# A change to a kernel

A Trainium2 kernel in raw Bass. Each change is traced through the code before it is run; then its result is given, and at the end why.

## The inputs

From the reference program:

~~~python
kernel_name = 'mk_gnn_preln_d1_gnn_r8_7be8d4'
_drawn_inputs = setup_inputs
def setup_inputs(seed: int=0):
    np.random.seed(seed)
    _w = jnp.asarray
    def _rec_inputs():
        import jax
        import jax.numpy as jnp
        _gk = jax.random.key(seed)
        x = -0.0006008 + 1.001 * jax.random.normal(jax.random.fold_in(_gk, 1), (6250, 256), jnp.float32)
        _s = jax.random.randint(jax.random.fold_in(_gk, 2), (100000,), 0, 6250, jnp.int32)
        _d = jax.random.randint(jax.random.fold_in(_gk, 3), (100000,), 0, 6250, jnp.int32)
        _loop = jnp.arange(6250, dtype=jnp.int32)
        src = jnp.concatenate([_s, _d, _loop])
        dst = jnp.concatenate([_d, _s, _loop])
        _o = jnp.argsort(dst, stable=True)
        src = src[_o]
        dst = dst[_o]
        edge_attr_64 = 0.000151818 + 1.00006 * jax.random.normal(jax.random.fold_in(_gk, 12), (206250, 64), jnp.float32)
        return (x, src, dst, edge_attr_64)
    x, src, dst, edge_attr_64 = _rec_inputs()
    def _L0_gnn_setup():
        import jax, jax.numpy as jnp
        import numpy as np
        N_NODES = 1250
        N_EDGES = 40000
        HIDDEN = 256
        N_RBF = 64
        key = jax.random.key(seed)
        k = jax.random.split(key, 8)
        h = jax.random.normal(k[0], (N_NODES, HIDDEN), dtype=jnp.float32)
        i = jax.random.randint(k[1], (N_EDGES,), 0, N_NODES)
        j = jax.random.randint(k[2], (N_EDGES,), 0, N_NODES)
        rbf = jax.random.normal(k[3], (N_EDGES, N_RBF), dtype=jnp.float32)
        s1 = 1.0 / np.sqrt(HIDDEN + N_RBF)
        s2 = 1.0 / np.sqrt(HIDDEN)
        W1 = jax.random.uniform(k[4], (HIDDEN + N_RBF, HIDDEN), minval=-s1, maxval=s1, dtype=jnp.float32)
        b1 = jax.random.uniform(k[5], (HIDDEN,), minval=-s1, maxval=s1, dtype=jnp.float32)
        W2 = jax.random.uniform(k[6], (HIDDEN, HIDDEN), minval=-s2, maxval=s2, dtype=jnp.float32)
        b2 = jax.random.uniform(k[7], (HIDDEN,), minval=-s2, maxval=s2, dtype=jnp.float32)
        return {'h': h, 'i': i, 'j': j, 'rbf': rbf, 'W1': W1, 'b1': b1, 'W2': W2, 'b2': b2}
    _L0_gnn_all = _L0_gnn_setup()
    _L0_gnn_in = {k: v for k, v in _L0_gnn_all.items() if k in ('W1', 'b1', 'W2', 'b2')}
    del _L0_gnn_all
    return {'x': x, 'src': src, 'dst': dst, 'edge_attr_64': edge_attr_64, 'L0_gnn_W1': _L0_gnn_in['W1'], 'L0_gnn_b1': _L0_gnn_in['b1'], 'L0_gnn_W2': _L0_gnn_in['W2'], 'L0_gnn_b2': _L0_gnn_in['b2']}
def setup_inputs(seed=0):
    import zlib
    import numpy as np
    out = dict(_drawn_inputs(seed))
    spreads = {}
    factors = {}
    for name, (base, spread) in spreads.items():
        noise = np.random.default_rng([zlib.crc32(name.encode()), seed]).standard_normal(out[name].shape)
        drawn = base * np.exp(spread * noise) if base else spread * noise
        out[name] = jnp.asarray(drawn.astype(out[name].dtype))
    for name, factor in factors.items():
        out[name] = (out[name] * factor).astype(out[name].dtype)
    return out
~~~

## The kernel

This version passes the check below. Parts that the changes do not touch are left out, as marked.

~~~python
import concourse.bass as bass
from concourse import mybir
from contextlib import ExitStack
P = 128
def gnn_layer_kernel(nc, x, src, dst, rbf, w1, b1, w2, b2, out):
    F32, I32, BF16 = mybir.dt.float32, mybir.dt.int32, mybir.dt.bfloat16
    ALU, ACT, AX = mybir.AluOpType, mybir.ActivationFunctionType, mybir.AxisListType
    ds = bass.ds
    N, C = x.shape
    E, R = rbf.shape
    KC = C // P
    NB = -(-N // P)
    NF = N // P
    NR = N - NF * P
    CB = 7
    EPS = 1e-5
    G = 4
    GE = G * P
    GROUPS = -(-E // GE)
    LAST = GROUPS - 1
    OLD = GROUPS * GE - E
    GT = -(-GROUPS // P)
    GL = GROUPS - (GT - 1) * P
    WN = P - R
    assert NR > 0 and NB % CB == 0 and NB % 2 == 1 and GROUPS % 2 == 1 and 0 < OLD < GE
    K = 4
    assert K == G
    W = C + 4
    Q = 8
    QB = P // Q
    V = W + Q
    NT = (NB + 1) * P
    ZR = NT // P // 2
    FAR = 2 * P
    p_dram = nc.dram_tensor("p_rows", (NB * P, C), F32).ap()
    tables = [nc.dram_tensor(f"table{k}", (NT, W), F32).ap() for k in range(K)]
    ends_dram = nc.dram_tensor("ends", (GT * P, 2), F32).ap()
    halves_dram = nc.dram_tensor("src_halves", (GT * P, 2, GE), BF16).ap()
# ... lines 39 to 41 left out
    with ctx:
        def sb(name, shape, dt=F32):
            return ctx.enter_context(nc.sbuf_tensor(name, shape, dt))
        def ps(name, shape, dt=F32):
            return ctx.enter_context(nc.psum_tensor(name, shape, dt))
        def sem(name):
            return ctx.enter_context(nc.semaphore(name))
        def sems(name, n):
            return [sem(f"{name}{i}") for i in range(n)]
        ident = sb("ident", [P, P])
        ones2 = sb("ones2", [2, P], BF16)
        w1a = sb("w1a", [P, KC, C])
        w2s = sb("w2s", [P, KC, C])
        b1b = sb("b1b", [P, C])
        b2b = sb("b2b", [P, C])
        zero = sb("zero", [P, ZR * W])
        bits = sb("bits", [P, Q])
        belowf = sb("belowf", [P, Q])
        below = sb("below", [P, Q], I32)
# ... lines 61 to 67 left out
        mom = sb("mom", [P, 4, NB])
        rstd = sb("rstd", [P, NB])
        nmr = sb("nmr", [P, NB])
        hs = sb("hs", [P, 2, C])
        hT = sb("hT", [P, 2, KC, P])
        prow = sb("prow", [P, 2, C])
        src_rows = sb("src_rows", [P, GT, GE], I32)
        dst_rows = sb("dst_rows", [P, GT, GE], I32)
        src_f = sb("src_f", [P, GT, GE])
# ... lines 77 to 101 left out
        shifted = sb("shifted", [P, G])
        rows = sb("rows", [P, 2, G], I32)
        dst_index = sb("dst_index", [P, 2, G], I32)
        slots = 2 * G * C
        assert 2 * slots + 2 * K * W <= ZR * W
        gathered_rows = zero[:, 0:slots].rearrange("p (s j c) -> p s j c", s=2, j=G)
        pre = zero[:, slots:2 * slots].rearrange("p (s j c) -> p s j c", s=2, j=G)
        tabs = zero[:, 2 * slots:2 * slots + 2 * K * W].rearrange("p (s k w) -> p s k w", s=2, k=K)
        pair = sb("pair", [P, 2, K // 2, W])
        cnt = sb("cnt", [P, 2, 1])
        sT, base, outs = hT, hs, prow
        ps_t = ps("ps_t", [P, G, P])
        ps_b = ps("ps_b", [P, G, P])
        ps_z = ps("ps_z", [P, G, C])
        ps_s = ps("ps_s", [P, G, 512])
        consts_in, consts_done, pool_step = sem("consts_in"), sem("consts_done"), sem("pool_step")
        pool_turn, sp_turn, dve_step, dve_misc = sem("pool_turn"), sem("sp_turn"), sem("dve_step"), sem("dve_misc")
        zero_ready, tables_zero, pad_ready = sem("zero_ready"), sem("tables_zero"), sem("pad_ready")
        rows_clear, ends_in, ends_ready, ends_out = sem("rows_clear"), sem("ends_in"), sem("ends_ready"), sem("ends_out")
        spans_in, general_ready, halves_ready, halves_out = (
            sem("spans_in"), sem("general_ready"), sem("halves_ready"), sem("halves_out"))
        line_ready, cols_ps, cols_sb = sem("line_ready"), sem("cols_ps"), sem("cols_sb")
        x_in, stats_ready = sem("x_in"), sem("stats_ready")
        var_ready, std_ready, norm_ready = sem("var_ready"), sem("std_ready"), sem("norm_ready")
        h_ready, h_added, hT_ps, hT_sb = sem("h_ready"), sem("h_added"), sem("hT_ps"), sem("hT_sb")
        p_ps, p_sb, p_out = sem("p_ps"), sem("p_sb"), sems("p_out", 2)
        rbf_in, window_in, line_in = sems("rbf_in", 2), sems("window_in", 2), sems("line_in", 2)
        onehot_ready, lhs_ps, lhs_sb = sem("onehot_ready"), sem("lhs_ps"), sem("lhs_sb")
        z_ps, silu_ready, bcast_ps, same_ready = sem("z_ps"), sem("silu_ready"), sem("bcast_ps"), sem("same_ready")
        sums_ps, sums_sb, lead_step, rows_ready = sem("sums_ps"), sem("sums_sb"), sem("lead_step"), sem("rows_ready")
        scattered = sems("scattered", K)
        index_ready, gathered, pre_ready = sem("index_ready"), sems("gathered", 2), sem("pre_ready")
        tabs_in, out_done = sems("tabs_in", 2), sems("out_done", 2)
        pair_ready, sT_ps, sT_sb, agg_ps = sem("pair_ready"), sem("sT_ps"), sem("sT_sb"), sem("agg_ps")
        cnt_ready, base_ready, out_ready = sem("cnt_ready"), sem("base_ready"), sem("out_ready")
        block = ctx.enter_context(nc.Block())
        def over_blocks(eng, step):
            step(0, 0, 0, P, True)
            step(1, 0, 1, P, True)
            with eng.Fori(1, NF // 2) as q:
                step(q * 2, q, 0, P, False)
                step(q * 2 + 1, q, 1, P, False)
            step(NB - 1, NF // 2, 0, NR, False)
        def over_turns(eng, turn):
            turn(0, 0, 0)
            turn(1, 0, 1)
            with eng.Fori(1, LAST // 2 - 1) as q:
                turn(q * 2, q, 0)
                turn(q * 2 + 1, q, 1)
            for t in range(LAST - 2, LAST + 2):
                turn(t, t // 2, t % 2)
        def known(t):
            return isinstance(t, int)
        def exists(g):
            return not known(g) or 0 <= g <= LAST
        def before(g):
            return not known(g) or g >= 2
        @block.sync
        def _(sp):
            sp.wait_ge(rows_clear, 2)
            full = (GT - 1) * P
# ... lines 163 to 178 left out
            sp.dma_start(all_ends[:, :, :].rearrange("p g k -> p (g k)"),
                         ends_dram.rearrange("g k -> (g k)").partition_broadcast(P)).then_inc(spans_in, 16)
            sp.wait_ge(halves_ready, 2)
            sp.dma_start(halves_dram.rearrange("(t r) h c -> r t h c", r=P), halves[:, :, :, :]).then_inc(halves_out, 16)
            def store_p(b, q, s, n, first):
                sp.wait_ge(p_sb, b + 1)
                sp.sem_inc(sp_turn)
                sp.dma_start(p_dram[ds(b * P, P), :], prow[:, s, :]).then_inc(p_out[s], 16)
            over_blocks(sp, store_p)
            sp.wait_ge(halves_out, 16)
            sp.wait_ge(p_out[0], 16 * (NB // 2 + 1))
            sp.wait_ge(p_out[1], 16 * (NB // 2))
            sp.wait_ge(line_ready, 1)
            def load_rbf(g, q, s):
                if before(g):
                    sp.wait_ge(lhs_ps, g - 1)
                    sp.sem_inc(sp_turn)
                r = rbf_last if known(g) and g == LAST else rbf_groups[ds(g, 1)].rearrange("a p j r -> (a p) j r")
                sp.dma_start(feats[:, s, :, 0:R], r).then_inc(rbf_in[s], 16)
            def load_window(g, q, s):
                if before(g):
                    sp.wait_ge(z_ps, g - 1)
                    sp.sem_inc(sp_turn)
                first = sp.value_load(base_words[0:1, ds(g, 1)], min_val=0, max_val=NB * P - WN)
                sp.dma_start(rhs[R:P, s, :], p_dram[ds(first, WN), :]).then_inc(window_in[s], 16)
            def load_line(g, q, s):
                if before(g):
                    sp.wait_ge(bcast_ps, g - 1)
                    sp.sem_inc(sp_turn)
                sp.dma_start(src_line[:, s, :], halves_dram[ds(g, 1)].rearrange("a h c -> (a h) c")
                             ).then_inc(line_in[s], 16)
            def loads(t, q, s):
                if known(t) and t == 0:
                    load_rbf(0, 0, 0)
                if exists(t + 1):
                    load_rbf(t + 1, q + s, 1 - s)
                if exists(t):
                    load_window(t, q, s)
                    load_line(t, q, s)
            over_turns(sp, loads)
            for k in range(K):
                sp.wait_ge(scattered[k], 16 * GROUPS)
            def load_tables(b, q, s, n, first):
                if not first:
                    sp.wait_ge(pair_ready, b - 1)
                    sp.sem_inc(sp_turn)
                for k in range(K):
                    sp.dma_start(tabs[:, s, k, :], tables[k][ds(b * P, P), :]).then_inc(tabs_in[s], 16)
            over_blocks(sp, load_tables)
        @block.gpsimd
        def _(pool):
            steps = [0]
            def step(ins):
                steps[0] += 1
                ins.then_inc(pool_step, 1)
                pool.wait_ge(pool_step, steps[0])
# ... lines 235 to 265 left out
            for s in range(2):
                pool.memset(act_rows[:, s, :, C + 1:W], 0.0)
                pool.memset(act_rows[:, s, :, C:C + 1], 1.0)
                for j in range(G):
                    last = pool.tensor_copy(act_rows[:, s, j, W:V], bits[:, :])
            last.then_inc(consts_done, 1)
            def add_h(b, q, s, n, first):
                pool.wait_ge(h_ready, b + 1)
                pool.tensor_tensor(xh[:, ds(b, 1), :].rearrange("p a c -> p (a c)"),
                                   xh[:, ds(b, 1), :].rearrange("p a c -> p (a c)"), hs[:, s, :],
                                   ALU.add).then_inc(h_added, 1)
            over_blocks(pool, add_h)
            def scatter(g, q, s):
                pool.wait_ge(rows_ready, g + 1)
                pool.sem_inc(pool_turn)
                for j in range(G):
                    if not (known(g) and g == 0):
                        pool.wait_ge(scattered[j], 16 * g)
                        pool.sem_inc(pool_turn)
                    pool.indirect_dma_start(tables[j][:, :], bass.IndirectOffsetOnAxis(rows[:, s, j:j + 1], 0),
                                            sums[:, s, j, 0:W], None, compute_op=ALU.add
                                            ).then_inc(scattered[j], 16)
            def gather(g, q, s):
                pool.wait_ge(index_ready, g + 1)
                if before(g):
                    pool.sem_inc(pool_turn)
                    pool.wait_ge(pre_ready, g - 1)
                pool.sem_inc(pool_turn)
                for j in range(G):
                    pool.indirect_dma_start(gathered_rows[:, s, j, :], None, p_dram[:, :],
                                            bass.IndirectOffsetOnAxis(dst_index[:, s, j:j + 1], 0)
                                            ).then_inc(gathered[s], 16)
            pool.wait_ge(tables_zero, 16 * K * NT // (ZR * P))
            pool.wait_ge(p_out[0], 16 * (NB // 2 + 1))
            pool.wait_ge(p_out[1], 16 * (NB // 2))
            pool.wait_ge(general_ready, 1)
            flag = pool.value_load(general[0:1, 0:1], min_val=0, max_val=1)
            with pool.If(flag):
                def with_gather(t, q, s):
                    if exists(t):
                        gather(t, q, s)
                    if exists(t - 1):
                        scatter(t - 1, q - 1 + s, 1 - s)
                over_turns(pool, with_gather)
            with pool.Else():
                def scatter_only(t, q, s):
                    if exists(t - 1):
                        scatter(t - 1, q - 1 + s, 1 - s)
                over_turns(pool, scatter_only)
            def store(b, q, s, n, first):
                pool.wait_ge(out_ready, b + 1)
                pool.dma_start(out[ds(b * P, n), :], outs[0:n, s, :]).then_inc(out_done[s], 16)
            over_blocks(pool, store)
            pool.wait_ge(out_done[0], 16 * (NB // 2 + 1))
            pool.wait_ge(out_done[1], 16 * (NB // 2))
        @block.scalar
        def _(act):
            for a, b in ((w1a[:, :, :], w1[0:C, :].rearrange("(k p) c -> p k c", p=P)),
                         (rhs[0:R, 0, :], w1[C:C + R, :]), (rhs[0:R, 1, :], w1[C:C + R, :]),
                         (w2s[:, :, :], w2.rearrange("(k p) c -> p k c", p=P)),
                         (b1b[:, :], b1.partition_broadcast(P)), (b2b[:, :], b2.partition_broadcast(P))):
                act.dma_start(a, b).then_inc(consts_in, 16)
            act.wait_ge(x_in, 16 * (NB // CB + 1))
            act.wait_ge(zero_ready, 1)
            for k in range(K):
                for lo in range(0, NT, ZR * P):
                    act.dma_start(tables[k][lo:lo + ZR * P, :].rearrange("(p r) w -> p (r w)", p=P),
                                  zero[:, :]).then_inc(tables_zero, 16)
            act.wait_ge(var_ready, 1)
            act.activation(rstd[:, :], mom[:, 3, :], ACT.Sqrt).then_inc(std_ready, 1)
            act.wait_ge(norm_ready, 1)
            def make_h(b, q, s, n, first):
                if not first:
                    act.wait_ge(hT_ps, b - 1)
                    act.wait_ge(h_added, b - 1)
                bb = ds(b, 1)
                act.activation(hs[:, s, :], xh[:, bb, :].rearrange("p a c -> p (a c)"), ACT.Relu,
                               bias=nmr[:, bb], scale=rstd[:, bb]).then_inc(h_ready, 1)
            over_blocks(act, make_h)
            def copy_lhs(g, q, s):
                act.wait_ge(lhs_ps, g + 1)
                if before(g):
                    act.wait_ge(z_ps, g - 1)
                act.activation(lhs[:, s, :], ps_t[:, :, :].rearrange("p a b -> p (a b)"),
                               ACT.Copy).then_inc(lhs_sb, 1)
            def silu(g, q, s, gathers):
                act.wait_ge(pre_ready if gathers else z_ps, g + 1)
                if before(g):
                    act.wait_ge(sums_ps, 2 * g - 2)
                act.activation(act_rows[:, s, :, 0:C], pre[:, s, :, :] if gathers else ps_z[:, :, :],
                               ACT.Silu).then_inc(silu_ready, 1)
            def turns(gathers):
                def turn(t, q, s):
                    if known(t) and t == 0:
                        copy_lhs(0, 0, 0)
                    if exists(t + 1):
                        copy_lhs(t + 1, q + s, 1 - s)
                    if exists(t):
                        silu(t, q, s, gathers)
                over_turns(act, turn)
            act.wait_ge(consts_done, 2)
            act.wait_ge(general_ready, 1)
            flag = act.value_load(general[0:1, 0:1], min_val=0, max_val=1)
            with act.If(flag):
                turns(True)
            with act.Else():
                turns(False)
            def copy_sT(b, q, s, n, first):
                act.wait_ge(sT_ps, b + 1)
                if not first:
                    act.wait_ge(agg_ps, b - 1)
                act.activation(sT[:, s, :, :], ps_t[:, 2 * s:2 * s + 2, :], ACT.Copy).then_inc(sT_sb, 1)
            over_blocks(act, copy_sT)
        @block.tensor
        def _(pe):
            pe.wait_ge(consts_done, 1)
            pe.wait_ge(consts_in, 16 * 6)
            for n, (rows_, t) in enumerate([(r, t) for r in (src_f, dst_f) for t in range(GT)]):
# ... lines 384 to 388 left out
                for j in range(G):
                    last = pe.transpose(bank[:, j, :], rows_[:, t, :].rearrange("r (p j) -> r j p", j=G)[:, j, :],
                                        ident[:, :])
                last.then_inc(cols_ps, 1)
            def node(b, q, s, n, first):
                pe.wait_ge(h_ready, b + 1)
                if not first:
                    pe.wait_ge(hT_sb, b - 1)
                for k in range(KC):
                    last = pe.transpose(ps_s[:, s, k * P:(k + 1) * P], hs[:, s, k * P:(k + 1) * P], ident[:, :])
                last.then_inc(hT_ps, 1)
                pe.wait_ge(hT_sb, b + 1)
                if not first:
                    pe.wait_ge(p_sb, b - 1)
                for k in range(KC):
                    last = pe.matmul(ps_s[:, 2 + s, 0:C], hT[:, s, k, :], w1a[:, k, :],
                                     start=(k == 0), stop=(k == KC - 1))
                last.then_inc(p_ps, 1)
            over_blocks(pe, node)
            pe.wait_ge(p_sb, NB)
            pe.wait_ge(cols_sb, 2 * GT)
            pe.wait_ge(consts_done, 2)
            def transpose(g, q, s):
                pe.wait_ge(rbf_in[s], 16 * (q + 1))
                pe.wait_ge(onehot_ready, g + 1)
                if not (known(g) and g == 0):
                    pe.wait_ge(lhs_sb, g)
                for j in range(G):
                    last = pe.transpose(ps_t[:, j, :], feats[:, s, j, :], ident[:, :])
                last.then_inc(lhs_ps, 1)
            def product(g, q, s):
                pe.wait_ge(lhs_sb, g + 1)
                pe.wait_ge(window_in[s], 16 * (q + 1))
                if not (known(g) and g == 0):
                    pe.wait_ge(silu_ready, g)
                for j in range(G):
                    last = pe.matmul(ps_z[:, j, :], lhs[:, s, j * P:(j + 1) * P], rhs[:, s, :],
                                     start=True, stop=True)
                last.then_inc(z_ps, 1)
            def broadcast(g, q, s):
                pe.wait_ge(line_in[s], 16 * (q + 1))
                if not (known(g) and g == 0):
                    pe.wait_ge(same_ready, g)
                pe.matmul(ps_b[:, :, :].rearrange("p a b -> p (a b)"), ones2[:, :], src_line[:, s, :],
                          start=True, stop=True).then_inc(bcast_ps, 1)
# ... lines 434 to 443 left out
            def turn(t, q, s):
                if known(t) and t == 0:
                    transpose(0, 0, 0)
                if exists(t + 1):
                    transpose(t + 1, q + s, 1 - s)
                if exists(t):
                    product(t, q, s)
                    broadcast(t, q, s)
                if exists(t - 1):
                    sum_same(t - 1, q - 1 + s, 1 - s)
            over_turns(pe, turn)
            pe.wait_ge(sums_sb, 2 * GROUPS)
            def finish(b, q, s, n, first):
                pe.wait_ge(pair_ready, b + 1)
                if not first:
                    pe.wait_ge(sT_sb, b - 1)
                for k in range(KC):
                    for i in range(K // 2):
                        last = pe.matmul(ps_t[:, 2 * s + k, :], pair[:, s, i, k * P:(k + 1) * P], ident[:, :],
                                         start=(i == 0), stop=(i == K // 2 - 1))
                last.then_inc(sT_ps, 1)
                pe.wait_ge(sT_sb, b + 1)
                if not first:
                    pe.wait_ge(out_ready, b - 1)
                for k in range(KC):
                    last = pe.matmul(ps_s[:, s, 0:C], sT[:, s, k, :], w2s[:, k, :],
                                     start=(k == 0), stop=(k == KC - 1))
                last.then_inc(agg_ps, 1)
            over_blocks(pe, finish)
        @block.vector
        def _(dve):
            steps = [0]
            def chain(ins):
                steps[0] += 1
                ins.then_inc(dve_step, 1)
                dve.wait_ge(dve_step, steps[0])
# ... lines 480 to 541 left out
            dve.scalar_tensor_tensor(out=nmr[:, :], in0=mom[:, 0, :], scalar=-0.5, in1=rstd[:, :],
                                     op0=ALU.mult, op1=ALU.mult).then_inc(norm_ready, 1)
            dve.wait_ge(consts_in, 16 * 6)
            def node(b, q, s, n, first):
                dve.wait_ge(hT_ps, b + 1)
                if not first:
                    dve.wait_ge(p_ps, b - 1)
                dve.tensor_copy(hT[:, s, :, :].rearrange("p k n -> p (k n)"),
                                ps_s[:, s, 0:C]).then_inc(hT_sb, 1)
                dve.wait_ge(p_ps, b + 1)
                if not first:
                    dve.wait_ge(p_out[s], 16 * q)
                dve.tensor_tensor(prow[:, s, :], ps_s[:, 2 + s, 0:C], b1b[:, :], ALU.add).then_inc(p_sb, 1)
            over_blocks(dve, node)
            dve.wait_ge(consts_done, 2)
            def onehot(g, q, s):
                if before(g):
                    dve.wait_ge(lhs_ps, g - 1)
                dve.tensor_tensor(feats[:, s, :, R:R + WN],
                                  window_col[:, :].unsqueeze(1).to_broadcast([P, G, WN]),
                                  dst_cols[:, ds(g * G, G)].unsqueeze(2).to_broadcast([P, G, WN]),
                                  ALU.is_equal).then_inc(onehot_ready, 1)
            def equal_src(g, q, s):
                dve.wait_ge(bcast_ps, g + 1)
                if before(g):
                    dve.wait_ge(sums_ps, 2 * g - 2)
                dve.tensor_tensor(same[:, s, :, :], ps_b[:, :, :],
                                  src_cols[:, ds(g * G, G)].unsqueeze(2).to_broadcast([P, G, P]),
                                  ALU.is_equal).then_inc(same_ready, 1)
            def copy_sums(g, q, s):
                if before(g):
                    for k in range(K):
                        dve.wait_ge(scattered[k], 16 * (g - 1))
                for i in range(2):
                    dve.wait_ge(sums_ps, 2 * g + i + 1)
                    dve.tensor_copy(sums[:, s, 2 * i:2 * i + 2, :],
                                    ps_s[:, 2 * i:2 * i + 2, 0:V]).then_inc(sums_sb, 1)
            def leading_rows(g, q, s):
                def link(ins, n):
                    ins.then_inc(lead_step, 1)
                    dve.wait_ge(lead_step, 4 * g + n)
# ... lines 583 to 590 left out
            def index(g, q, s):
                dve.tensor_scalar(dst_index[:, s, :], dst_cols[:, ds(g * G, G)], float(-FAR), None,
                                  ALU.add).then_inc(index_ready, 1)
            def add_gathered(g, q, s):
                dve.wait_ge(gathered[s], 16 * G * (q + 1))
                dve.wait_ge(z_ps, g + 1)
                if before(g):
                    dve.wait_ge(silu_ready, g - 1)
                dve.tensor_tensor(pre[:, s, :, :], ps_z[:, :, :], gathered_rows[:, s, :, :],
                                  ALU.add).then_inc(pre_ready, 1)
            def turns(gathers):
                def turn(t, q, s):
                    if known(t) and t == 0:
                        onehot(0, 0, 0)
                        onehot(1, 0, 1)
                        if gathers:
                            index(0, 0, 0)
                    if gathers and exists(t + 1):
                        index(t + 1, q + s, 1 - s)
                    if exists(t + 2):
                        onehot(t + 2, q + 1, s)
                    if exists(t):
                        equal_src(t, q, s)
                    if exists(t - 1):
                        copy_sums(t - 1, q - 1 + s, 1 - s)
                        leading_rows(t - 1, q - 1 + s, 1 - s)
                    if gathers and exists(t):
                        add_gathered(t, q, s)
                over_turns(dve, turn)
            flag = dve.value_load(general[0:1, 0:1], min_val=0, max_val=1)
            with dve.If(flag):
                turns(True)
            with dve.Else():
                turns(False)
            dve.wait_ge(h_added, NB)
            def finish(b, q, s, n, first):
                dve.wait_ge(tabs_in[s], 16 * K * (q + 1))
                if not first:
                    dve.wait_ge(sT_ps, b - 1)
                dve.tensor_tensor(pair[:, s, :, :], tabs[:, s, 0:K // 2, :], tabs[:, s, K // 2:K, :],
                                  ALU.add).then_inc(pair_ready, 1)
                dve.wait_ge(pair_ready, b + 1)
                dve.tensor_tensor(cnt[:, s, :], pair[:, s, 0, C:C + 1], pair[:, s, 1, C:C + 1],
                                  ALU.add).then_inc(cnt_ready, 1)
                dve.wait_ge(cnt_ready, b + 1)
                dve.scalar_tensor_tensor(out=base[:, s, :], in0=b2b[:, :], scalar=cnt[:, s, :],
                                         in1=xh[:, ds(b, 1), :].rearrange("p a c -> p (a c)"),
                                         op0=ALU.mult, op1=ALU.add).then_inc(base_ready, 1)
                dve.wait_ge(base_ready, b + 1)
                dve.wait_ge(agg_ps, b + 1)
                if not first:
                    dve.wait_ge(out_done[s], 16 * q)
                dve.tensor_tensor(outs[:, s, :], ps_s[:, s, 0:C], base[:, s, :], ALU.add).then_inc(out_ready, 1)
            over_blocks(dve, finish)
_INS = ['x', 'src', 'dst', 'edge_attr_64', 'L0_gnn_W1', 'L0_gnn_b1', 'L0_gnn_W2', 'L0_gnn_b2']
_OUTS = [((6250, 256), 'float32')]
def kernel(**inputs):
# ... lines 648 to 653 left out
    for name in _INS:
        a = _np.ascontiguousarray(inputs[name])
        arrays[f"in_{name}_dram"] = a
        args.append(nc.dram_tensor(f"in_{name}_dram", a.shape, _mybir.dt.from_np(a.dtype), kind="ExternalInput").ap())
    for i, (shape, dtype) in enumerate(_OUTS):
        dt = _mybir.dt.from_np(_np.dtype(dtype))
        args.append(nc.dram_tensor(f"out_{i}_dram", shape, dt, kind="ExternalOutput").ap())
# ... lines 661 to 664 left out
~~~

## The check

Each version is built for the chip and then run in the instruction-level simulator with its race detector on. The run must end, and the outputs must be finite and agree with the reference within bounds. A version can fail by a data race, a semaphore race, a deadlock, NaN or inf, wrong values, a read of memory that it has not written, or a refusal by the build. The simulator fills memory that was never written with NaN and refuses most reads of bytes that still belong to an earlier tile. The race detector takes semaphore waits and drains, with what follows from them, as order. Queue order serves between TensorE's matmuls and transposes, except in the row-tile case below; on another engine it does not order a compute instruction's write after an earlier compute instruction's read, whatever the distance. It also counts as data races, when nothing orders them, two engines on one PSUM bank and 32-partition quadrant, reads included; two matmuls from different row tiles of one tiling mode into one bank and quadrant; and two Pool instructions in which different Q7 cores both read or both write the same 16 partitions, the cores being counted from each operand's start partition. A wait on an engine's compute instruction covers its earlier compute instructions. Most reads of SBUF or PSUM bytes last written under another tensor's name are refused, padding included.

## Change 1, to the kernel above

~~~diff
--- before.py
+++ after.py
@@ -30,7 +30,9 @@
     QB = P // Q
     V = W + Q
     NT = (NB + 1) * P
-    ZR = NT // P // 2
+    ZR = NT // P // 5
+    assert ZR * P * 5 == NT
+    U = 4
     FAR = 2 * P
     p_dram = nc.dram_tensor("p_rows", (NB * P, C), F32).ap()
     tables = [nc.dram_tensor(f"table{k}", (NT, W), F32).ap() for k in range(K)]
@@ -54,7 +56,8 @@
         w2s = sb("w2s", [P, KC, C])
         b1b = sb("b1b", [P, C])
         b2b = sb("b2b", [P, C])
-        zero = sb("zero", [P, ZR * W])
+        area = sb("area", [P, max(4 * G * C, U * K * W, ZR * W)])
+        zero = area[:, 0:ZR * W]
         bits = sb("bits", [P, Q])
         belowf = sb("belowf", [P, Q])
         below = sb("below", [P, Q], I32)
@@ -68,9 +71,9 @@
         mom = sb("mom", [P, 4, NB])
         rstd = sb("rstd", [P, NB])
         nmr = sb("nmr", [P, NB])
-        hs = sb("hs", [P, 2, C])
-        hT = sb("hT", [P, 2, KC, P])
-        prow = sb("prow", [P, 2, C])
+        hs = sb("hs", [P, U, C])
+        hT = sb("hT", [P, U, KC, P])
+        prow = sb("prow", [P, U, C])
         src_rows = sb("src_rows", [P, GT, GE], I32)
         dst_rows = sb("dst_rows", [P, GT, GE], I32)
         src_f = sb("src_f", [P, GT, GE])
@@ -102,14 +105,12 @@
         shifted = sb("shifted", [P, G])
         rows = sb("rows", [P, 2, G], I32)
         dst_index = sb("dst_index", [P, 2, G], I32)
-        slots = 2 * G * C
-        assert 2 * slots + 2 * K * W <= ZR * W
-        gathered_rows = zero[:, 0:slots].rearrange("p (s j c) -> p s j c", s=2, j=G)
-        pre = zero[:, slots:2 * slots].rearrange("p (s j c) -> p s j c", s=2, j=G)
-        tabs = zero[:, 2 * slots:2 * slots + 2 * K * W].rearrange("p (s k w) -> p s k w", s=2, k=K)
-        pair = sb("pair", [P, 2, K // 2, W])
-        cnt = sb("cnt", [P, 2, 1])
-        sT, base, outs = hT, hs, prow
+        gathered_rows = area[:, 0:2 * G * C].rearrange("p (s j c) -> p s j c", s=2, j=G)
+        pre = area[:, 2 * G * C:4 * G * C].rearrange("p (s j c) -> p s j c", s=2, j=G)
+        tabs = area[:, 0:U * K * W].rearrange("p (s k w) -> p s k w", s=U, k=K)
+        pair = sb("pair", [P, U, K // 2, W])
+        cnt = sb("cnt", [P, U, 1])
+        base = hs
         ps_t = ps("ps_t", [P, G, P])
         ps_b = ps("ps_b", [P, G, P])
         ps_z = ps("ps_z", [P, G, C])
@@ -124,38 +125,45 @@
         x_in, stats_ready = sem("x_in"), sem("stats_ready")
         var_ready, std_ready, norm_ready = sem("var_ready"), sem("std_ready"), sem("norm_ready")
         h_ready, h_added, hT_ps, hT_sb = sem("h_ready"), sem("h_added"), sem("hT_ps"), sem("hT_sb")
-        p_ps, p_sb, p_out = sem("p_ps"), sem("p_sb"), sems("p_out", 2)
+        p_ps, p_sb, p_out = sem("p_ps"), sem("p_sb"), sems("p_out", U)
         rbf_in, window_in, line_in = sems("rbf_in", 2), sems("window_in", 2), sems("line_in", 2)
         onehot_ready, lhs_ps, lhs_sb = sem("onehot_ready"), sem("lhs_ps"), sem("lhs_sb")
         z_ps, silu_ready, bcast_ps, same_ready = sem("z_ps"), sem("silu_ready"), sem("bcast_ps"), sem("same_ready")
         sums_ps, sums_sb, lead_step, rows_ready = sem("sums_ps"), sem("sums_sb"), sem("lead_step"), sem("rows_ready")
         scattered = sems("scattered", K)
         index_ready, gathered, pre_ready = sem("index_ready"), sems("gathered", 2), sem("pre_ready")
-        tabs_in, out_done = sems("tabs_in", 2), sems("out_done", 2)
+        tabs_in, out_done = sems("tabs_in", U), sems("out_done", U)
         pair_ready, sT_ps, sT_sb, agg_ps = sem("pair_ready"), sem("sT_ps"), sem("sT_sb"), sem("agg_ps")
         cnt_ready, base_ready, out_ready = sem("cnt_ready"), sem("base_ready"), sem("out_ready")
         block = ctx.enter_context(nc.Block())
-        def over_blocks(eng, step):
-            step(0, 0, 0, P, True)
-            step(1, 0, 1, P, True)
-            with eng.Fori(1, NF // 2) as q:
-                step(q * 2, q, 0, P, False)
-                step(q * 2 + 1, q, 1, P, False)
-            step(NB - 1, NF // 2, 0, NR, False)
+        def over(eng, turn, n, whole, end):
+            for t in range(n):
+                turn(t, 0, t)
+            with eng.Fori(1, whole // n) as q:
+                for s in range(n):
+                    turn(q * n + s, q, s)
+            for t in range(whole // n * n, end):
+                turn(t, t // n, t % n)
+        def over_blocks(eng, turn, behind=0):
+            over(eng, turn, U, NF, NB + behind)
         def over_turns(eng, turn):
-            turn(0, 0, 0)
-            turn(1, 0, 1)
-            with eng.Fori(1, LAST // 2 - 1) as q:
-                turn(q * 2, q, 0)
-                turn(q * 2 + 1, q, 1)
-            for t in range(LAST - 2, LAST + 2):
-                turn(t, t // 2, t % 2)
+            over(eng, turn, 2, LAST - 2, LAST + 2)
         def known(t):
             return isinstance(t, int)
-        def exists(g):
-            return not known(g) or 0 <= g <= LAST
+        def stage(do, n, count, t, q, s, d, *more):
+            if not known(t) or 0 <= t + d < count:
+                do(t + d, q + (s + d) // n, (s + d) % n, *more)
+        def block_stage(do, t, q, s, d=0):
+            stage(do, U, NB, t, q, s, d)
+        def group_stage(do, t, q, s, d, *more):
+            stage(do, 2, GROUPS, t, q, s, d, *more)
         def before(g):
             return not known(g) or g >= 2
+        def refills(b):
+            return not known(b) or b >= U
+        def rows_of(b):
+            return NR if known(b) and b == NB - 1 else P
+        PER_SLOT = [len(range(s, NB, U)) for s in range(U)]
         @block.sync
         def _(sp):
             sp.wait_ge(rows_clear, 2)
@@ -180,14 +188,14 @@
                          ends_dram.rearrange("g k -> (g k)").partition_broadcast(P)).then_inc(spans_in, 16)
             sp.wait_ge(halves_ready, 2)
             sp.dma_start(halves_dram.rearrange("(t r) h c -> r t h c", r=P), halves[:, :, :, :]).then_inc(halves_out, 16)
-            def store_p(b, q, s, n, first):
+            def store_p(b, q, s):
                 sp.wait_ge(p_sb, b + 1)
                 sp.sem_inc(sp_turn)
                 sp.dma_start(p_dram[ds(b * P, P), :], prow[:, s, :]).then_inc(p_out[s], 16)
             over_blocks(sp, store_p)
             sp.wait_ge(halves_out, 16)
-            sp.wait_ge(p_out[0], 16 * (NB // 2 + 1))
-            sp.wait_ge(p_out[1], 16 * (NB // 2))
+            for s in range(U):
+                sp.wait_ge(p_out[s], 16 * PER_SLOT[s])
             sp.wait_ge(line_ready, 1)
             def load_rbf(g, q, s):
                 if before(g):
@@ -210,17 +218,15 @@
             def loads(t, q, s):
                 if known(t) and t == 0:
                     load_rbf(0, 0, 0)
-                if exists(t + 1):
-                    load_rbf(t + 1, q + s, 1 - s)
-                if exists(t):
-                    load_window(t, q, s)
-                    load_line(t, q, s)
+                group_stage(load_rbf, t, q, s, 1)
+                group_stage(load_window, t, q, s, 0)
+                group_stage(load_line, t, q, s, 0)
             over_turns(sp, loads)
             for k in range(K):
                 sp.wait_ge(scattered[k], 16 * GROUPS)
-            def load_tables(b, q, s, n, first):
-                if not first:
-                    sp.wait_ge(pair_ready, b - 1)
+            def load_tables(b, q, s):
+                if refills(b):
+                    sp.wait_ge(pair_ready, b - U + 1)
                     sp.sem_inc(sp_turn)
                 for k in range(K):
                     sp.dma_start(tabs[:, s, k, :], tables[k][ds(b * P, P), :]).then_inc(tabs_in[s], 16)
@@ -269,7 +275,7 @@
                 for j in range(G):
                     last = pool.tensor_copy(act_rows[:, s, j, W:V], bits[:, :])
             last.then_inc(consts_done, 1)
-            def add_h(b, q, s, n, first):
+            def add_h(b, q, s):
                 pool.wait_ge(h_ready, b + 1)
                 pool.tensor_tensor(xh[:, ds(b, 1), :].rearrange("p a c -> p (a c)"),
                                    xh[:, ds(b, 1), :].rearrange("p a c -> p (a c)"), hs[:, s, :],
@@ -296,28 +302,26 @@
                                             bass.IndirectOffsetOnAxis(dst_index[:, s, j:j + 1], 0)
                                             ).then_inc(gathered[s], 16)
             pool.wait_ge(tables_zero, 16 * K * NT // (ZR * P))
-            pool.wait_ge(p_out[0], 16 * (NB // 2 + 1))
-            pool.wait_ge(p_out[1], 16 * (NB // 2))
+            for s in range(U):
+                pool.wait_ge(p_out[s], 16 * PER_SLOT[s])
             pool.wait_ge(general_ready, 1)
             flag = pool.value_load(general[0:1, 0:1], min_val=0, max_val=1)
             with pool.If(flag):
                 def with_gather(t, q, s):
-                    if exists(t):
-                        gather(t, q, s)
-                    if exists(t - 1):
-                        scatter(t - 1, q - 1 + s, 1 - s)
+                    group_stage(gather, t, q, s, 0)
+                    group_stage(scatter, t, q, s, -1)
                 over_turns(pool, with_gather)
             with pool.Else():
                 def scatter_only(t, q, s):
-                    if exists(t - 1):
-                        scatter(t - 1, q - 1 + s, 1 - s)
+                    group_stage(scatter, t, q, s, -1)
                 over_turns(pool, scatter_only)
-            def store(b, q, s, n, first):
+            def store(b, q, s):
                 pool.wait_ge(out_ready, b + 1)
-                pool.dma_start(out[ds(b * P, n), :], outs[0:n, s, :]).then_inc(out_done[s], 16)
+                n = rows_of(b)
+                pool.dma_start(out[ds(b * P, n), :], prow[0:n, s, :]).then_inc(out_done[s], 16)
             over_blocks(pool, store)
-            pool.wait_ge(out_done[0], 16 * (NB // 2 + 1))
-            pool.wait_ge(out_done[1], 16 * (NB // 2))
+            for s in range(U):
+                pool.wait_ge(out_done[s], 16 * PER_SLOT[s])
         @block.scalar
         def _(act):
             for a, b in ((w1a[:, :, :], w1[0:C, :].rearrange("(k p) c -> p k c", p=P)),
@@ -325,7 +329,7 @@
                          (w2s[:, :, :], w2.rearrange("(k p) c -> p k c", p=P)),
                          (b1b[:, :], b1.partition_broadcast(P)), (b2b[:, :], b2.partition_broadcast(P))):
                 act.dma_start(a, b).then_inc(consts_in, 16)
-            act.wait_ge(x_in, 16 * (NB // CB + 1))
+            act.wait_ge(spans_in, 16)
             act.wait_ge(zero_ready, 1)
             for k in range(K):
                 for lo in range(0, NT, ZR * P):
@@ -334,14 +338,23 @@
             act.wait_ge(var_ready, 1)
             act.activation(rstd[:, :], mom[:, 3, :], ACT.Sqrt).then_inc(std_ready, 1)
             act.wait_ge(norm_ready, 1)
-            def make_h(b, q, s, n, first):
-                if not first:
-                    act.wait_ge(hT_ps, b - 1)
-                    act.wait_ge(h_added, b - 1)
+            def make_h(b, q, s):
+                if refills(b):
+                    act.wait_ge(hT_ps, b - U + 1)
+                    act.wait_ge(h_added, b - U + 1)
                 bb = ds(b, 1)
                 act.activation(hs[:, s, :], xh[:, bb, :].rearrange("p a c -> p (a c)"), ACT.Relu,
                                bias=nmr[:, bb], scale=rstd[:, bb]).then_inc(h_ready, 1)
-            over_blocks(act, make_h)
+            def copy_hT(b, q, s):
+                act.wait_ge(hT_ps, b + 1)
+                if refills(b):
+                    act.wait_ge(p_ps, b - U + 1)
+                act.activation(hT[:, s, :, :].rearrange("p k n -> p (k n)"), ps_s[:, s, 0:C],
+                               ACT.Copy).then_inc(hT_sb, 1)
+            def node(t, q, s):
+                block_stage(make_h, t, q, s)
+                block_stage(copy_hT, t, q, s, -1)
+            over_blocks(act, node, 1)
             def copy_lhs(g, q, s):
                 act.wait_ge(lhs_ps, g + 1)
                 if before(g):
@@ -358,10 +371,8 @@
                 def turn(t, q, s):
                     if known(t) and t == 0:
                         copy_lhs(0, 0, 0)
-                    if exists(t + 1):
-                        copy_lhs(t + 1, q + s, 1 - s)
-                    if exists(t):
-                        silu(t, q, s, gathers)
+                    group_stage(copy_lhs, t, q, s, 1)
+                    group_stage(silu, t, q, s, 0, gathers)
                 over_turns(act, turn)
             act.wait_ge(consts_done, 2)
             act.wait_ge(general_ready, 1)
@@ -370,11 +381,12 @@
                 turns(True)
             with act.Else():
                 turns(False)
-            def copy_sT(b, q, s, n, first):
+            def copy_sT(b, q, s):
                 act.wait_ge(sT_ps, b + 1)
-                if not first:
-                    act.wait_ge(agg_ps, b - 1)
-                act.activation(sT[:, s, :, :], ps_t[:, 2 * s:2 * s + 2, :], ACT.Copy).then_inc(sT_sb, 1)
+                if refills(b):
+                    act.wait_ge(agg_ps, b - U + 1)
+                act.activation(hT[:, s, :, :].rearrange("p k n -> p (k n)"), ps_s[:, s, 0:C],
+                               ACT.Copy).then_inc(sT_sb, 1)
             over_blocks(act, copy_sT)
         @block.tensor
         def _(pe):
@@ -390,21 +402,25 @@
                     last = pe.transpose(bank[:, j, :], rows_[:, t, :].rearrange("r (p j) -> r j p", j=G)[:, j, :],
                                         ident[:, :])
                 last.then_inc(cols_ps, 1)
-            def node(b, q, s, n, first):
+            def transpose_h(b, q, s):
                 pe.wait_ge(h_ready, b + 1)
-                if not first:
-                    pe.wait_ge(hT_sb, b - 1)
+                if refills(b):
+                    pe.wait_ge(hT_sb, b - U + 1)
                 for k in range(KC):
                     last = pe.transpose(ps_s[:, s, k * P:(k + 1) * P], hs[:, s, k * P:(k + 1) * P], ident[:, :])
                 last.then_inc(hT_ps, 1)
+            def product_h(b, q, s):
                 pe.wait_ge(hT_sb, b + 1)
-                if not first:
-                    pe.wait_ge(p_sb, b - 1)
+                if refills(b):
+                    pe.wait_ge(p_sb, b - U + 1)
                 for k in range(KC):
-                    last = pe.matmul(ps_s[:, 2 + s, 0:C], hT[:, s, k, :], w1a[:, k, :],
+                    last = pe.matmul(ps_s[:, s, C:2 * C], hT[:, s, k, :], w1a[:, k, :],
                                      start=(k == 0), stop=(k == KC - 1))
                 last.then_inc(p_ps, 1)
-            over_blocks(pe, node)
+            def node(t, q, s):
+                block_stage(transpose_h, t, q, s)
+                block_stage(product_h, t, q, s, -1)
+            over_blocks(pe, node, 1)
             pe.wait_ge(p_sb, NB)
             pe.wait_ge(cols_sb, 2 * GT)
             pe.wait_ge(consts_done, 2)
@@ -444,32 +460,33 @@
             def turn(t, q, s):
                 if known(t) and t == 0:
                     transpose(0, 0, 0)
-                if exists(t + 1):
-                    transpose(t + 1, q + s, 1 - s)
-                if exists(t):
-                    product(t, q, s)
-                    broadcast(t, q, s)
-                if exists(t - 1):
-                    sum_same(t - 1, q - 1 + s, 1 - s)
+                group_stage(transpose, t, q, s, 1)
+                group_stage(product, t, q, s, 0)
+                group_stage(broadcast, t, q, s, 0)
+                group_stage(sum_same, t, q, s, -1)
             over_turns(pe, turn)
             pe.wait_ge(sums_sb, 2 * GROUPS)
-            def finish(b, q, s, n, first):
+            def transpose_sums(b, q, s):
                 pe.wait_ge(pair_ready, b + 1)
-                if not first:
-                    pe.wait_ge(sT_sb, b - 1)
+                if refills(b):
+                    pe.wait_ge(sT_sb, b - U + 1)
                 for k in range(KC):
                     for i in range(K // 2):
-                        last = pe.matmul(ps_t[:, 2 * s + k, :], pair[:, s, i, k * P:(k + 1) * P], ident[:, :],
-                                         start=(i == 0), stop=(i == K // 2 - 1))
+                        last = pe.matmul(ps_s[:, s, k * P:(k + 1) * P], pair[:, s, i, k * P:(k + 1) * P],
+                                         ident[:, :], start=(i == 0), stop=(i == K // 2 - 1))
                 last.then_inc(sT_ps, 1)
+            def product_sums(b, q, s):
                 pe.wait_ge(sT_sb, b + 1)
-                if not first:
-                    pe.wait_ge(out_ready, b - 1)
+                if refills(b):
+                    pe.wait_ge(out_ready, b - U + 1)
                 for k in range(KC):
-                    last = pe.matmul(ps_s[:, s, 0:C], sT[:, s, k, :], w2s[:, k, :],
+                    last = pe.matmul(ps_s[:, s, C:2 * C], hT[:, s, k, :], w2s[:, k, :],
                                      start=(k == 0), stop=(k == KC - 1))
                 last.then_inc(agg_ps, 1)
-            over_blocks(pe, finish)
+            def finish(t, q, s):
+                block_stage(transpose_sums, t, q, s)
+                block_stage(product_sums, t, q, s, -1)
+            over_blocks(pe, finish, 1)
         @block.vector
         def _(dve):
             steps = [0]
@@ -542,17 +559,12 @@
             dve.scalar_tensor_tensor(out=nmr[:, :], in0=mom[:, 0, :], scalar=-0.5, in1=rstd[:, :],
                                      op0=ALU.mult, op1=ALU.mult).then_inc(norm_ready, 1)
             dve.wait_ge(consts_in, 16 * 6)
-            def node(b, q, s, n, first):
-                dve.wait_ge(hT_ps, b + 1)
-                if not first:
-                    dve.wait_ge(p_ps, b - 1)
-                dve.tensor_copy(hT[:, s, :, :].rearrange("p k n -> p (k n)"),
-                                ps_s[:, s, 0:C]).then_inc(hT_sb, 1)
+            def add_b1(b, q, s):
                 dve.wait_ge(p_ps, b + 1)
-                if not first:
+                if refills(b):
                     dve.wait_ge(p_out[s], 16 * q)
-                dve.tensor_tensor(prow[:, s, :], ps_s[:, 2 + s, 0:C], b1b[:, :], ALU.add).then_inc(p_sb, 1)
-            over_blocks(dve, node)
+                dve.tensor_tensor(prow[:, s, :], ps_s[:, s, C:2 * C], b1b[:, :], ALU.add).then_inc(p_sb, 1)
+            over_blocks(dve, add_b1)
             dve.wait_ge(consts_done, 2)
             def onehot(g, q, s):
                 if before(g):
@@ -569,10 +581,10 @@
                                   src_cols[:, ds(g * G, G)].unsqueeze(2).to_broadcast([P, G, P]),
                                   ALU.is_equal).then_inc(same_ready, 1)
             def copy_sums(g, q, s):
-                if before(g):
-                    for k in range(K):
-                        dve.wait_ge(scattered[k], 16 * (g - 1))
                 for i in range(2):
+                    if before(g):
+                        dve.wait_ge(scattered[2 * i], 16 * (g - 1))
+                        dve.wait_ge(scattered[2 * i + 1], 16 * (g - 1))
                     dve.wait_ge(sums_ps, 2 * g + i + 1)
                     dve.tensor_copy(sums[:, s, 2 * i:2 * i + 2, :],
                                     ps_s[:, 2 * i:2 * i + 2, 0:V]).then_inc(sums_sb, 1)
@@ -605,17 +617,14 @@
                         onehot(1, 0, 1)
                         if gathers:
                             index(0, 0, 0)
-                    if gathers and exists(t + 1):
-                        index(t + 1, q + s, 1 - s)
-                    if exists(t + 2):
-                        onehot(t + 2, q + 1, s)
-                    if exists(t):
-                        equal_src(t, q, s)
-                    if exists(t - 1):
-                        copy_sums(t - 1, q - 1 + s, 1 - s)
-                        leading_rows(t - 1, q - 1 + s, 1 - s)
-                    if gathers and exists(t):
-                        add_gathered(t, q, s)
+                    if gathers:
+                        group_stage(index, t, q, s, 1)
+                    group_stage(onehot, t, q, s, 2)
+                    group_stage(equal_src, t, q, s, 0)
+                    group_stage(copy_sums, t, q, s, -1)
+                    group_stage(leading_rows, t, q, s, -1)
+                    if gathers:
+                        group_stage(add_gathered, t, q, s, 0)
                 over_turns(dve, turn)
             flag = dve.value_load(general[0:1, 0:1], min_val=0, max_val=1)
             with dve.If(flag):
@@ -623,25 +632,31 @@
             with dve.Else():
                 turns(False)
             dve.wait_ge(h_added, NB)
-            def finish(b, q, s, n, first):
+            def add_tables(b, q, s):
                 dve.wait_ge(tabs_in[s], 16 * K * (q + 1))
-                if not first:
-                    dve.wait_ge(sT_ps, b - 1)
+                if refills(b):
+                    dve.wait_ge(sT_ps, b - U + 1)
                 dve.tensor_tensor(pair[:, s, :, :], tabs[:, s, 0:K // 2, :], tabs[:, s, K // 2:K, :],
                                   ALU.add).then_inc(pair_ready, 1)
                 dve.wait_ge(pair_ready, b + 1)
                 dve.tensor_tensor(cnt[:, s, :], pair[:, s, 0, C:C + 1], pair[:, s, 1, C:C + 1],
                                   ALU.add).then_inc(cnt_ready, 1)
+            def add_b2(b, q, s):
                 dve.wait_ge(cnt_ready, b + 1)
                 dve.scalar_tensor_tensor(out=base[:, s, :], in0=b2b[:, :], scalar=cnt[:, s, :],
                                          in1=xh[:, ds(b, 1), :].rearrange("p a c -> p (a c)"),
                                          op0=ALU.mult, op1=ALU.add).then_inc(base_ready, 1)
+            def add_up(b, q, s):
                 dve.wait_ge(base_ready, b + 1)
                 dve.wait_ge(agg_ps, b + 1)
-                if not first:
+                if refills(b):
                     dve.wait_ge(out_done[s], 16 * q)
-                dve.tensor_tensor(outs[:, s, :], ps_s[:, s, 0:C], base[:, s, :], ALU.add).then_inc(out_ready, 1)
-            over_blocks(dve, finish)
+                dve.tensor_tensor(prow[:, s, :], ps_s[:, s, C:2 * C], base[:, s, :], ALU.add).then_inc(out_ready, 1)
+            def finish(t, q, s):
+                block_stage(add_tables, t, q, s)
+                block_stage(add_b2, t, q, s, -1)
+                block_stage(add_up, t, q, s, -2)
+            over_blocks(dve, finish, 2)
 _INS = ['x', 'src', 'dst', 'edge_attr_64', 'L0_gnn_W1', 'L0_gnn_b1', 'L0_gnn_W2', 'L0_gnn_b2']
 _OUTS = [((6250, 256), 'float32')]
 def kernel(**inputs):
~~~

### Trace

1. The diff, hunk by hunk.
- `ZR` goes from 25 to 10 and `U = 4` is added.
- `area` replaces `zero`, which becomes a view of it.
- `hs`, `hT`, `prow`, `pair`, `cnt`, `tabs` get 4 slots. `tabs` moves to offset 0 of `area`, over `gathered_rows` and `pre`.
- `p_out`, `tabs_in`, `out_done` become 4 semaphores each.
- `over`, `stage`, `refills`, `rows_of`, `PER_SLOT` replace the loop helpers.
- SP: `store_p`, `loads`, `load_tables` are rewritten on the helpers.
- Pool: `add_h`, the turns and `store` likewise.
- ACT: `x_in` wait becomes `spans_in`; `copy_hT` moves here from DVE; `copy_sT` reads `ps_s[:, s, 0:C]`.
- PE: `transpose_h` and `transpose_sums` write `ps_s[:, s, 0:C]`; `product_h` and `product_sums` write `ps_s[:, s, C:2*C]`, one turn behind.
- DVE: `add_b1`; `copy_sums` waits split by half; `finish` split into three stages.

2. Constants. N=6250, NB=49, NF=48, NR=106, NT=6400, W=260, GROUPS=403, LAST=402. ZR·P·5=6400 holds. Zeroing takes 5 DMAs per table, 20 in all, 320 counts, and the Pool wait is 16·4·6400//1280=320. `area` is max(4096, 4160, 2600)=4160 words against 6500 before, 9360 bytes less. Growth: `hs`, `hT`, `prow` 2048 bytes each, `pair` 4160, `cnt` 8, total 10312. Net growth is under 1 KiB; the full total cannot be formed. PER_SLOT=[13,12,12,12], summing to 49.

3. Loop helpers. `over_blocks`: t=0..3 static, `Fori(1,12)` gives 4..47, tail 48..48+behind. With d=-1, s=0: q-1, slot 3, correct for block 4q-1. With d=-2 at t=4: block 2, q=0, slot 2. Inside the loop the lowest block for d=-1 is 3 and for d=-2 is 2, and these are not `known`, so `refills` is true. `copy_hT(3)` waits `p_ps >= 0`, which is harmless. `add_up(2)` waits `out_done[2] >= 16·(q-1)` = 0. `add_up(3)` at t=5 has q+(1-2)//4 = 0, also 0. No wait value is negative. `over_turns`: whole=400, `Fori(1,200)` gives 2..399, tail 400..403. The old loop was `Fori(1, 201-1)` with tail `range(400,404)`, so the ranges match.

4. PSUM layout. `ps_s` is [P,4,512] fp32, so slot s is exactly one 2 KiB bank. The transposes of block b fill columns 0:256 of bank s and the product fills columns 256:512 of the same bank, on all 128 partitions. The Trainium skill, PSUM — Partial Sum Buffer, states that two engines on one bank and quadrant collide even on disjoint columns. Each bank has three users: PE, ACT (`copy_hT`) and DVE (`add_b1`). Each pair needs an order.

5. Within one block b. `copy_hT(b)` waits `hT_ps >= b+1`. `product_h(b)` waits `hT_sb >= b+1`. `add_b1(b)` waits `p_ps >= b+1`. The chain transpose, ACT read, product, DVE read is ordered. The product's `start=True` clears written-bits of the bank after the ACT copy has finished, and nothing accumulates on columns 0:256 afterwards.

6. Reuse of bank s: is `transpose_h(b+4)` ordered after the DVE read `add_b1(b)`? Take block 4 on bank 0. Its own waits are `h_ready >= 5` and `hT_sb >= 1`. PE program order: turn 0 T0; turn 1 T1, P0; turn 2 T2, P1; turn 3 T3, P2; turn 4 T4, P3. P0..P2 are static with `refills` false and have no `p_sb` wait. P3 waits `p_sb >= 0` and comes after T4. So PE has not waited on `p_sb` before T4.

7. Could the order arrive through another engine? `h_ready >= 5` comes from `make_h(4)`, which waits `hT_ps >= 1` and `h_added >= 1`. `h_added` comes from Pool `add_h`, which waits only `h_ready`. ACT's earlier instructions are `make_h(0..3)` and `copy_hT(0..2)`, which wait only on `hT_ps`. The latest DVE event that ACT has seen is `norm_ready`, which precedes `add_b1(0)`. No path leads from `p_sb` to T4. PE's write of `ps_s[:, 0, 0:128]` for block 4 and DVE's read `ps_s[:, 0, C:2*C]` in `add_b1(0)` are unordered on bank 0.

8. Middle trip. T(b) in turn b follows P(b-2) in turn b-1, which waited `p_sb >= b-5`, covering `add_b1` up to block b-6. T(b) needs block b-4, that is `p_sb >= b-3`. For b=20 it has seen 15 and needs 17. The gap is present on every reuse up to T48. The old code kept products in banks 2+s and transposes in banks s, so the pair never met.

9. ACT against DVE on bank s. `copy_hT(4)` waits `hT_ps >= 5` and `p_ps >= 1`, and neither implies `p_sb >= 1`. Its read of bank 0 is unordered with the read in `add_b1(0)`, and reads count as a conflict too.

10. SBUF slots of the node phase. `hs[s]` rewrite in `make_h(b)` waits `hT_ps` and `h_added >= b-3`, covering both readers. `hT[s]` rewrite waits `p_ps >= b-3`. `prow[s]` rewrite waits `p_out[s] >= 16q`. No deadlock: `make_h(4)` needs T0 and `add_h(0)`; `copy_hT(3)` needs T3, which needs only `h_ready >= 4`. The ACT copy from PSUM to SBUF in fp32 is a legal operand pair.

11. The removed `x_in` wait on ACT. The zeroing DMAs read only `zero`, guarded by `zero_ready`. `make_h` reads `xh` after `norm_ready`, which comes from DVE statistics whose waits lie in left-out lines. `spans_in` has one DMA increment of 16 in the printed lines. The memset of `zero` is left out as well.

12. `tabs` over `gathered_rows` and `pre`. `load_tables` follows `scattered[k] >= 16·403`. The last scatter waits `rows_ready`, set in `leading_rows`; the link from `silu` through `sum_same` is left out. Pool issues scatters only after `tables_zero >= 320`, so the overwrite of the `zero` bytes follows the zeroing reads. All views share the name `area`, and `tabs` is fully written by DMA before `add_tables` reads it.

13. `copy_sums`: half i writes `sums[:, s, 2i:2i+2]`, read by scatters j=2i and 2i+1 of group g-2, and it waits exactly those two at 16(g-1). That closes it.

14. Finish phase, bank s again. `transpose_sums(4)` waits `pair_ready >= 5` and `sT_sb >= 1`. DVE order: `add_up(0)` in turn 2, `add_tables(4)` in turn 4. `pair_ready >= 5` is an increment of a later DVE instruction, which covers `add_up(0)`. This reuse is ordered, and `copy_sT(4)` follows through `sT_ps >= 5`. `add_up(b)` needs `agg_ps >= b+1`; PE's `product_sums(0)` sits after `transpose_sums(1)`, needing `pair_ready >= 2`, given in DVE turn 1, so there is no cycle. `base[s]` is rewritten in `add_b2(b+4)` after `cnt_ready >= b+5`, raised after `add_up(b)`.

15. Weighing. Counts, loops and the finish phase close. The node phase leaves PE's transpose for block 4, and ACT's copy after it, unordered with DVE's read of bank 0 in `add_b1(0)`. No semaphore path exists on any schedule, and the gap repeats for 45 blocks early in the run. The forecast is a PSUM bank data race on `ps_s`.

Verdict before the run: it fails with a data race (chance of passing: 6 in 100).

### Result

The version failed with a data race.

~~~text
PsumBankConflict: PSUM bank conflict (core 0): PE WRITE(ps_s) and the earlier DVE READ(ps_s) both use PSUM bank 4, partitions 0-31, and nothing orders them: the earlier instruction is DVE instruction #98 and engine PE is only synchronized with DVE instructions through #97.
Prior Instruction I-2149 : DVE TensorTensor wait:S[p_ps]>=1 out=[dt.float32@prow_set:[[1024, 128], [1, 256]]] in=[dt.float32@ps_s_set+256:[[2048, 128], [1, 256]], dt.float32@b1b_set:[[256, 128], [1, 256]]] op=AluOpType.add  update:S[p_sb]++1
Current Instruction I-1579 :  PE Matmult wait:S[hT_sb]>=R[PE_tmp_1576] out=[dt.float32@ps_s_set:[[2048, 128], [1, 128]]] in=[dt.float32@ident_set:[[128, 128], [1, 128]], dt.float32@hs_set:[[1024, 128], [1, 128]]] start_tensor_calc=True stop_tensor_calc=True is_transpose=True tile_size=(128, 128) tile_position=(0, 0) 
~~~

## Trying a fix

Steps 6 and 7 found this. PE I-1579 is `transpose_h` of a reused slot. DVE #98, I-2149, is `add_b1(0)`, reading `ps_s` from column 256 of bank 4. `transpose_h` must wait on `p_sb` for block b-4; `copy_hT` (step 9) then follows through `hT_ps`.

~~~diff
--- before.py
+++ after.py
@@ -406,5 +406,5 @@
                 pe.wait_ge(h_ready, b + 1)
                 if refills(b):
-                    pe.wait_ge(hT_sb, b - U + 1)
+                    pe.wait_ge(p_sb, b - U + 1)
                 for k in range(KC):
                     last = pe.transpose(ps_s[:, s, k * P:(k + 1) * P], hs[:, s, k * P:(k + 1) * P], ident[:, :])
~~~

`p_sb >= b - 3` puts `add_b1(b-4)` before the transpose that refills its bank, and before `copy_hT(b)`. The dropped `hT_sb` count was already awaited by `product_h(b-4)`, in turn b-3. That turn also issues the product which the new wait needs, so no cycle arises. The finish phase is ordered by `pair_ready`. What remains is a fault hidden in later phases, through the overlaid `area` or left-out lines; the printed chains there close, so a pass is likely. Chance of passing: 87 in 100.

The patched version passed the check.

The run confirms the cause, and the patched version passed; it was not run on a chip. The patch cures the fault: on each reuse, `transpose_h` now follows the bank's last DVE read. It gives up the freedom to start that transpose while the read is still pending. The wait on `p_sb` in `product_h` now repeats a count that PE has already awaited and could go; no run tested that.

## Why change 1 failed

The rule comes from the Trainium skill, PSUM — Partial Sum Buffer: two engines on one bank and quadrant need an order, even on disjoint columns. Before the change, products sat in `ps_s[:, 2 + s]`, in banks apart from the transposes.

A chip is harmed whenever the two accesses overlap: PSUM_COLLISION and possibly wrong reads (not run).

The trace in hindsight. Steps 6 and 7 decided it, naming the reported pair; step 8's 15 against 17 recounts correctly. Sync "through #97" against #98 fits step 7's `norm_ready` claim.

Two slips. Steps 6, 7, 9 and 15 say "bank 0"; slot 0 of `ps_s` is bank 4, so "bank s" elsewhere and step 8's "banks 2+s" and "banks s" are slot numbers too. Step 10 says T3 "needs only `h_ready >= 4`"; it also stands behind `product_h` of block 1, which waits `hT_sb >= 2`. No deadlock follows.

Step 9's second pair, `copy_hT` against `add_b1`, was not reported; in the patched version `hT_ps` carries the new order to ACT. Steps 11 and 12 rested partly on left-out lines. The patched version leaves those parts of the change as they were and passed, so the check found no fault in them.

To carry over. When a change packs two results into different columns of one PSUM bank, list every engine that touches the bank and check that any two accesses by different engines to the same bank and 32-partition quadrant are ordered, whichever columns they touch and reads included. The order may come through a chain of waits. Here the unchecked pair was the first write of a slot's reuse and an earlier read of other columns.
